# A change to a kernel

A Trainium2 kernel in Tile. Each change is traced through the code before it is run; then its result is given, and at the end why.

## The kernel

This version passes the check below. Parts that the changes do not touch are left out, as marked.

~~~python
import math
from contextlib import ExitStack
import numpy as np
import concourse.bass as bass
import concourse.tile as tile
from concourse import mybir
from concourse.masks import make_identity, make_upper_triangular
from concourse._compat import with_exitstack
F32 = mybir.dt.float32
I32 = mybir.dt.int32
AF = mybir.ActivationFunctionType
ALU = mybir.AluOpType
AX = mybir.AxisListType
ENG = mybir.EngineType
PSUM = bass.MemoryType.PSUM
DRAM = bass.MemoryType.DRAM
P = 128
B, S, D = 4, 512, 256
T = B * S
NT = T // P
TB = S // P
DC = D // P
EPS = 1e-5
ATTN = {
# ... lines 25 to 27 left out
E0, K0, F0 = 8, 2, 1024
CAP = max(1, math.ceil(math.ceil(T * K0 * 1.25) / E0))
CT = CAP // P
SLOTS = E0 * CAP
CLAMP = 10000.0
E1, K1, F1 = 15, 3, 256
E1S = E1 + 2
FC = F1 // P
PAIR = 2 * P
NPAIR = (T * K1 + E1 * (PAIR - 1)) // PAIR
ROW = D + 2
WROW = DC * 2 * F1 + 2 * FC
@with_exitstack
def decoder_kernel(ctx: ExitStack, tc: tile.TileContext, a: dict, out: bass.AP):
    nc = tc.nc
    const = ctx.enter_context(tc.tile_pool(name="const", bufs=1))
    small = ctx.enter_context(tc.tile_pool(name="small", bufs=4))
    dram = ctx.enter_context(tc.tile_pool(name="dram", bufs=1, space=DRAM))
    def after(ins, earlier, reason):
        for e in earlier:
            tc.add_manual_dep(
                ins, e.name,
                mybir.DependencyInfo(mybir.DependencyClass.Sync, mybir.DependencyReason.DATA),
                reason=reason,
            )
    x = [const.tile([P, TB, D], F32, name=f"x{b}") for b in range(B)]
    ctxT = [const.tile([P, DC, S], F32, name=f"ctxT{b}") for b in range(B)]
    def load(name, eng=None, pool=const, tag=None):
        src = a[name]
        t = pool.tile(list(src.shape), F32, name=tag or name, tag=tag or name)
        (eng or nc.sync).dma_start(t, src)
        return t
    def load_row(name, eng=None):
        src = a[name]
        t = const.tile([P, src.shape[1]], F32, name=name)
        (eng or nc.sync).dma_start(t, src.to_broadcast([P, src.shape[1]]))
        return t
    aw = {}
    def load_attention(L, names):
        for n in names:
            aw[L, n] = (load_row if n in ("bv", "bo") else load)(f"{n}{L}")
    nc.sync.dma_start(x[0], a["x"][0])
    load_attention(0, ("Wq", "bq", "mask", "bo"))
    nc.sync.dma_start(ctxT[0], a["ctxT"][0])
    load_attention(0, ("Wk", "bk", "Wv", "bv", "Wo"))
    for b in range(1, B):
        nc.sync.dma_start(x[b], a["x"][b])
        inputs = nc.sync.dma_start(ctxT[b], a["ctxT"][b]).ins
    load_attention(1, ("Wq", "Wk", "Wv", "bq", "bk", "mask", "bv", "Wo", "bo"))
    gamma, beta = load_row("gamma"), load_row("beta")
    wr0 = load("WrT0")
    mult1 = load("mult1")
    ident = const.tile([P, P], F32, name="ident")
    make_identity(nc, ident)
    upper = const.tile([P, P], F32, name="upper")
    make_upper_triangular(nc, upper, 1.0, diag=False)
    ones = const.tile([P, P], F32, name="ones")
    nc.gpsimd.memset(ones, 1.0)
    iota0 = const.tile([P, NT, E0], F32, name="iota0")
    nc.gpsimd.iota(iota0, pattern=[[0, NT], [1, E0]], base=0, channel_multiplier=0, allow_small_or_imprecise_dtypes=True)
    steps1 = const.tile([P, E1, T // PAIR], F32, name="steps1")
    nc.gpsimd.iota(steps1, pattern=[[0, E1], [PAIR, T // PAIR]], base=0, channel_multiplier=0, allow_small_or_imprecise_dtypes=True)
    earlier1 = const.tile([P, E1, E1], F32, name="earlier1")
# ... lines 91 to 93 left out
        base=0, pattern=[[1, E1], [-1, E1]], channel_multiplier=0,
    )
    pairno = const.tile([P, NPAIR, E1], F32, name="pairno")
    nc.gpsimd.iota(pairno, pattern=[[1, NPAIR], [0, E1]], base=0, channel_multiplier=0, allow_small_or_imprecise_dtypes=True)
    token1 = const.tile([P, NT, K1], I32, name="token1")
    nc.gpsimd.iota(token1, pattern=[[P, NT], [T, K1]], base=0, channel_multiplier=1)
    iota1 = const.tile([P, NT, E1], F32, name="iota1")
    nc.gpsimd.iota(iota1, pattern=[[0, NT], [1, E1]], base=0, channel_multiplier=0, allow_small_or_imprecise_dtypes=True)
    spare = const.tile([P, K0, NT], F32, name="spare")
    nc.gpsimd.iota(spare, pattern=[[T, K0], [P, NT]], base=SLOTS, channel_multiplier=1, allow_small_or_imprecise_dtypes=True)
    slots = dram.tile([SLOTS + K0 * T, D], F32, name="slots")
    yslots = dram.tile([SLOTS, D], F32, name="yslots")
    xs = dram.tile([NPAIR * PAIR, ROW], F32, name="xs")
    y1 = dram.tile([K1 * T + NPAIR * PAIR, D], F32, name="y1")
    w2s = dram.tile([E1S, P, FC * D], F32, name="w2s")
    early = ExitStack()
    w0p = early.enter_context(tc.tile_pool(name="w0p", bufs=2))
    def load_w0(e):
        w12 = w0p.tile([P, DC, 2 * F0], F32, name="w12", tag="w12")
        w3 = w0p.tile([P, F0 // P, D], F32, name="w3", tag="w3")
        nc.sync.dma_start(w12, a["W12T"][e])
        nc.sync.dma_start(w3, a["W3T"][e])
        return w12, w3
    EB = 4
    filling = ExitStack()
    zp = filling.enter_context(tc.tile_pool(name="fill", bufs=1))
    zero = zp.tile([P, 8 * D], F32, name="zero")
    nc.gpsimd.memset(zero, 0.0)
    behind = zp.tile([P, NPAIR * 2], I32, name="behind")
    nc.gpsimd.iota(behind, pattern=[[P, NPAIR * 2]], base=K1 * T, channel_multiplier=1)
    empties = []
    for i in range(2):
        empty = zp.tile([P, EB, ROW], F32, name=f"empty{i}")
        nc.gpsimd.memset(empty, 0.0)
        empties.append(empty)
    step = 8 * P
    zeros, zeros1 = [], []
    for r in range(0, SLOTS, step):
        zeros.append(
            nc.scalar.dma_start(slots[r : r + step, :].rearrange("(p k) d -> p (k d)", p=P), zero).ins
        )
        after(zeros[-1], [inputs], "loads first")
    for r in range(0, NPAIR * PAIR, EB * P):
        empty = empties[r // (EB * P) % 2]
        nc.gpsimd.tensor_copy(
            empty[:, :, D : D + 1], behind[:, r // P : r // P + EB].unsqueeze(2).bitcast(F32)
        )
        zeros1.append(
            nc.scalar.dma_start(xs[r : r + EB * P, :].rearrange("(n p) d -> p n d", p=P), empty).ins
        )
        after(zeros1[-1], [inputs], "loads first")
    def layer_norm(o, i):
        n = i.shape[1]
        mv = small.tile([P, n, 2], F32, name="mv", tag="mv")
        for k in range(n):
            st = small.tile([P, 6], F32, name="st", tag="st")
            nc.vector.bn_stats(st, i[:, k, :])
            nc.vector.bn_aggr(mv[:, k, :], st)
        ve = small.tile([P, n], F32, name="ve", tag="ve")
        nc.vector.tensor_scalar(ve, mv[:, :, 1], EPS, None, ALU.add)
        sd = small.tile([P, n], F32, name="sd", tag="sd")
        nc.scalar.activation(sd, ve, AF.Sqrt)
        r = small.tile([P, n], F32, name="r", tag="r")
        nc.vector.reciprocal(r, sd)
        t = small.tile([P, n], F32, name="t", tag="t")
        nc.vector.tensor_tensor(t, ve, r, ALU.mult)
        nc.vector.tensor_tensor(t, t, r, ALU.mult)
        nc.vector.tensor_scalar(t, t, -0.5, 1.5, ALU.mult, ALU.add)
        rs = small.tile([P, n], F32, name="rs", tag="rs")
        nc.vector.tensor_tensor(rs, r, t, ALU.mult)
        for k in range(n):
            nc.vector.tensor_scalar(
                o[:, k, :], i[:, k, :], mv[:, k, 0:1], rs[:, k : k + 1], ALU.subtract, ALU.mult
            )
    def transpose_batch(psp, o, i, tag="misc"):
        for c in range(DC):
            pt = psp.tile([P, S], F32, name="pt", tag=tag)
            for k in range(TB):
                nc.tensor.transpose(pt[:, k * P : (k + 1) * P], i[:, k, c * P : (c + 1) * P], ident)
            if c % 2 == 0:
                nc.vector.tensor_copy(o[:, c, :], pt)
            else:
                nc.scalar.copy(o[:, c, :], pt)
    def over(t, n):
        return t.unsqueeze(2).to_broadcast([P, NT, n])
    def softmax(pool, logits, n, eps=0.0):
        m = pool.tile([P, NT], F32, name="sm_max")
        nc.vector.tensor_reduce(m, logits, AX.X, ALU.max)
        pr = pool.tile([P, NT, n], F32, name="sm_probs")
        nc.vector.tensor_tensor(pr, logits, over(m, n), ALU.subtract)
        nc.scalar.activation(pr, pr, AF.Exp)
        s = pool.tile([P, NT], F32, name="sm_sum")
# ... lines 186 to 191 left out
    def largest(pool, probs, iota, n, k):
        left = pool.tile([P, NT, n], F32, name="left")
        nc.vector.tensor_copy(left, probs)
        top, chosen, index = [], [], []
        for i in range(k):
            m = pool.tile([P, NT], F32, name=f"top{i}")
            nc.vector.tensor_reduce(m, left, AX.X, ALU.max)
            at = pool.tile([P, NT, n], F32, name=f"at{i}")
            nc.vector.tensor_tensor(at, left, over(m, n), ALU.is_equal)
            nc.vector.scalar_tensor_tensor(at, at, -float(n), iota, ALU.mult, ALU.add)
            ix = pool.tile([P, NT], F32, name=f"ix{i}")
            nc.vector.tensor_reduce(ix, at, AX.X, ALU.min)
            ch = pool.tile([P, NT, n], F32, name=f"ch{i}")
# ... lines 205 to 212 left out
    LEAD = 11
    def attention(L):
        p = ATTN[L]
        H, HD, G, STEP, HELP = p["H"], p["HD"], p["G"], p["STEP"], p["HELP"]
        W = {n: aw[L, n] for n in ("Wq", "Wk", "Wv", "Wo", "bq", "bk", "bv", "bo", "mask")}
        shared = L == 0
        VR = HD + 1
        pools = ExitStack()
        ap = pools.enter_context(tc.tile_pool(name=f"at{L}", bufs=2))
        wp = pools.enter_context(tc.tile_pool(name=f"atw{L}", bufs=3))
        ps_sc = pools.enter_context(tc.tile_pool(name=f"ps_sc{L}", bufs=3, space=PSUM))
        ps_av = pools.enter_context(tc.tile_pool(name=f"ps_av{L}", bufs=1, space=PSUM))
        ps_m = pools.enter_context(tc.tile_pool(name=f"ps_m{L}", bufs=1, space=PSUM))
        negmax = []
        for s in range(2):
            t = ap.tile([P, TB, P], F32, name=f"negmax{s}", bufs=1)
            nc.gpsimd.memset(t, 0.0)
            negmax.append(t)
        vs = []
        for i in range(2):
            v = ap.tile([P, TB, H * 32], F32, name=f"v{i}", bufs=1)
            nc.gpsimd.memset(v, 0.0)
            r = v.rearrange("p t (h i) -> p (t h) i", i=32)
            if shared:
                r = v.rearrange("p t (h i) -> p (t h) i", i=64)
                for s in range(2):
                    at = s * (32 + VR) + HD
                    nc.gpsimd.memset(r[:, :, at : at + 1], 1.0)
            else:
                nc.gpsimd.memset(r[:, :, HD : HD + 1], 1.0)
            vs.append(v)
        xnT, q, k, qa, av, o, oT = {}, {}, {}, {}, {}, {}, {}
        def normalize(b):
            xn = ap.tile([P, TB, D], F32, name="xn", tag="xn", bufs=1)
            layer_norm(xn, x[b])
            nc.gpsimd.tensor_tensor(x[b], x[b], W["bo"].unsqueeze(1).to_broadcast([P, TB, D]), ALU.add)
            xnT[b] = (xn, ap.tile([P, DC, S], F32, name="xnT", tag="xnT"))
        def turn(b, c):
            xn, t = xnT[b]
            pt = ps_m.tile([P, S], F32, name="pt", tag="misc")
            for i in range(TB):
                nc.tensor.transpose(pt[:, i * P : (i + 1) * P], xn[:, i, c * P : (c + 1) * P], ident)
            (nc.vector.tensor_copy if c == 0 else nc.scalar.copy)(t[:, c, :], pt)
        def values(b, half):
            v = vs[b % 2]
            kts = range(TB) if shared else range(2 * half, 2 * half + 2)
            n = H * HD
            pv = ps_m.tile([P, len(kts), n], F32, name="pv", tag="misc")
# ... lines 261 to 284 left out
        def project(b, g, n):
            rhs = xnT[b][1] if n == "q" else ctxT[b]
            pp = ps_m.tile([P, S], F32, name="pp", tag="misc")
# ... lines 288 to 292 left out
            for s in range(2):
# ... lines 294 to 296 left out
                t = wp.tile([P, S], F32, name=n + "T", tag=n + "T", bufs=4)
                one = n == "k" and shared
                nc.scalar.activation(
                    t, pp, AF.Identity, bias=W["b" + n][:, 2 * g + s : 2 * g + s + 1],
                    scale=1.0 if one else W["mask"][:, s : s + 1],
                )
                (q if n == "q" else k)[b, g, s] = t
        def maximum(u, i):
            b, g, s = u
            qt, jj = divmod(i, 2)
            sc = ps_sc.tile([P, 2, S], F32, name="sc", tag="sc")
            for j2 in range(2):
                j = 2 * jj + j2
                nc.tensor.matmul(
                    sc[:, j2, :], q[u][32 * j : 32 * j + 32, qt * P : (qt + 1) * P],
                    k[u][32 * j : 32 * j + 32, :], start=True, stop=True,
                )
            heads = negmax[s].rearrange("p t (j i) -> p t j i", i=32)
            nc.vector.tensor_reduce(
                heads[:, qt, 2 * jj : 2 * jj + 2, HELP[s]], sc, AX.X, ALU.max, negate=True
            )
        def helper(u):
            b, g, s = u
            pt = ps_m.tile([P, S], F32, name="ptm", tag="misc")
            for qt in range(TB):
                nc.tensor.transpose(pt[:, qt * P : (qt + 1) * P], negmax[s][:, qt, :], ident)
            t = wp.tile([P, S], F32, name="qa", tag="qa", bufs=2)
            nc.vector.tensor_tensor(t, pt, q.pop(u), ALU.add)
            qa[u] = t
        es = {}
        def exponential(u, i):
            kt, jj = divmod(i, 2)
            sc = ps_sc.tile([P, 2, S], F32, name="sct", tag="sc")
            for j2 in range(2):
                j = 2 * jj + j2
                nc.tensor.matmul(
                    sc[:, j2, :], k[u][32 * j : 32 * j + 32, kt * P : (kt + 1) * P],
                    qa[u][32 * j : 32 * j + 32, :], start=True, stop=True,
                )
            t = wp.tile([P, 2, S], F32, name="es", tag="es", bufs=6)
            nc.scalar.activation(t, sc, AF.Exp, scale=p["scale"])
            es[u, kt, jj] = t
        def weigh(u, kt):
            b, g, s = u
            first, last = (s == 0, s == 1) if shared else (True, True)
            if kt == 0 and first:
                av[b, g] = ps_av.tile([P, S], F32, name="av", tag="av")
            for j in range(4):
                h = 32 * (8 * g + 2 * j + s)
                nc.tensor.matmul(
                    av[b, g][32 * j : 32 * j + 32, :], vs[b % 2][:, kt, h : h + 32],
                    es[u, kt, j // 2][:, j % 2, :],
                    start=(first and kt == 0), stop=(last and kt == TB - 1),
                )
        def divide(u):
            b, g, s = u
            avs = wp.tile([P, S], F32, name="avs", tag="avs", bufs=2)
            nc.scalar.copy(avs, av[b, g])
            def rest():
                pa = ps_m.tile([P, TB, P], F32, name="pa", tag="misc")
                for qt in range(TB):
                    nc.tensor.transpose(pa[:, qt, :], avs[:, qt * P : (qt + 1) * P], ident)
                n = 2 if shared else 1
                r = pa.rearrange("p t (j i) -> p (t j) i", i=32)[:, :, : n * VR]
                r = r.rearrange("p m (s i) -> p m s i", i=VR)
                rec = small.tile([P, TB * 4, n], F32, name="rec", tag="rec")
                nc.vector.reciprocal(rec, r[:, :, :, HD])
                if (b not in o):
                    o[b] = ap.tile([P, TB, H * HD], F32, name="o", tag="o")
                if shared:
                    nc.vector.tensor_tensor(
                        o[b].rearrange("p t (j s i) -> p (t j) s i", s=2, i=HD), r[:, :, :, :HD],
                        rec.unsqueeze(3).to_broadcast([P, TB * 4, 2, HD]), ALU.mult,
                    )
                else:
                    nc.vector.tensor_tensor(
                        o[b].rearrange("p t (g j s i) -> p t g j s i", g=G, s=2, i=HD)[:, :, g, :, s, :],
                        pa.rearrange("p t (j i) -> p t j i", i=32)[:, :, :, :HD],
                        rec.rearrange("p (t j) s -> p t (j s)", t=TB).unsqueeze(3).to_broadcast([P, TB, 4, HD]),
                        ALU.mult,
                    )
            return rest
        KO = min(P, H * HD)
        def turn_back(b, c):
            pt = ps_m.tile([P, S], F32, name="po_t", tag="misc")
            for qt in range(TB):
                nc.tensor.transpose(pt[:KO, qt * P : (qt + 1) * P], o[b][:, qt, c * KO : (c + 1) * KO], ident)
            if c == 0:
                oT[b] = ap.tile([P, G, S], F32, name="oT", tag="oT")
            nc.scalar.copy(oT[b][:KO, c, :], pt[:KO, :])
        def output(b, half):
            po = ps_m.tile([P, 2, D], F32, name="po", tag="misc")
            for i in range(2):
                qt = 2 * half + i
                for c in range(G):
                    nc.tensor.matmul(
                        po[:, i, :], oT[b][:KO, c, qt * P : (qt + 1) * P], W["Wo"][:KO, c, :],
                        start=(c == 0), stop=(c == G - 1),
                    )
            xs = x[b][:, 2 * half : 2 * half + 2, :]
            nc.vector.tensor_tensor(xs, po, xs, ALU.add)
        units = [(b, g, s) for b in range(B) for g in range(G) for s in range(2)]
        N = len(units)
        U = 2 * G
        others = []
        for b in range(B):
            at = 8 * U * b - LEAD
            others.append((at - 9, lambda b=b: normalize(b)))
            for c in range(DC):
                others.append((at - 6 + c, lambda b=b, c=c: turn(b, c)))
            for g in range(G):
                at = 8 * (U * b + 2 * g) - LEAD
                for i, n in enumerate("kq"):
                    others.append((at - 4 + i, lambda b=b, g=g, n=n: project(b, g, n)))
            at = 8 * U * b
            for half in range(1 if shared else 2):
                others.append((at - 3 + half, lambda b=b, half=half: values(b, half)))
            end = 8 * U * (b + 1)
            for c in range(G):
# ... lines 416 to 419 left out
        for n, u in enumerate(units):
            others.append((8 * n - 2, lambda u=u: helper(u)))
            if not shared or u[2] == 1:
                others.append((8 * n + 11, lambda u=u: rest.pop(u)()))
        steps = {}
        busy = set()
        for at, f in sorted(others, key=lambda x: x[0]):
            while at in busy:
                at += 1
            busy.add(at)
            steps[at] = f
        first, last = min(steps), max(max(steps), 8 * N + 12)
        with tc.manual_schedule(engines={ENG.PE, ENG.DVE, ENG.Activation}):
            for t in range(first, last + 1):
                n, i = divmod(t + LEAD, 8)
                if 0 <= n < N:
                    maximum(units[n], i)
                n, i = divmod(t, 8)
                if 0 <= n < N:
                    exponential(units[n], i)
                n, i = divmod(t - 3, 8)
                if 0 <= n < N and i % 2 == 0:
                    u = units[n]
                    weigh(u, i // 2)
                    if i == 6 and (not shared or u[2] == 1):
                        rest[u] = divide(u)
                if t in steps:
                    steps[t]()
        pools.close()
    attention(0)
    filling.close()
    with tc.tile_pool(name="m0", bufs=1) as mp:
        xn2 = mp.tile([P, NT, D], F32, name="xn2")
        logits = mp.tile([P, NT, E0], F32, name="logits")
        with tc.tile_pool(name="m0r", bufs=2) as mr, tc.tile_pool(
            name="ps_r", bufs=2, space=PSUM
        ) as ps_r, tc.tile_pool(name="ps_l", bufs=1, space=PSUM) as ps_l:
            lg = ps_l.tile([P, NT, E0], F32, name="lg")
            for b in range(B):
                xa = mr.tile([P, TB, D], F32, name="xa", tag="xa")
                layer_norm(xa, x[b])
                xb = xn2[:, b * TB : (b + 1) * TB, :]
                layer_norm(xb, xa)
                nc.gpsimd.tensor_tensor(xb, xb, gamma.unsqueeze(1).to_broadcast([P, TB, D]), ALU.mult)
                nc.gpsimd.tensor_tensor(xb, xb, beta.unsqueeze(1).to_broadcast([P, TB, D]), ALU.add)
                xbT = mr.tile([P, DC, S], F32, name="xbT", tag="xbT")
                transpose_batch(ps_r, xbT, xb)
                for k in range(TB):
                    for c in range(DC):
                        nc.tensor.matmul(
                            lg[:, b * TB + k, :], xbT[:, c, k * P : (k + 1) * P], wr0[:, c, :],
                            start=(c == 0), stop=(c == DC - 1),
                        )
            nc.vector.tensor_scalar(logits, lg, -CLAMP, CLAMP, ALU.max, ALU.min)
            def rt(name, shape=(NT, E0)):
                return mp.tile([P, *shape], F32, name=name)
            probs = softmax(mp, logits, E0, 1e-12)
            top, chosen, index = largest(mp, probs, iota0, E0, K0)
            both = rt("both")
            nc.vector.tensor_tensor(both, chosen[0], chosen[1], ALU.add)
            flat = both.rearrange("p t e -> p (t e)")
            before = ps_r.tile([P, NT, E0], F32, name="before", tag="before", bufs=1)
            nc.tensor.matmul(before.rearrange("p t e -> p (t e)"), upper, flat, start=True, stop=True)
            total = ps_r.tile([P, NT, E0], F32, name="total", tag="total", bufs=1)
# ... lines 484 to 496 left out
            for k in range(K0):
# ... lines 498 to 506 left out
                gi = mp.tile([P, NT], I32, name=f"gi{k}")
# ... lines 508 to 514 left out
                pi = mp.tile([P, NT], I32, name=f"pi{k}")
# ... lines 516 to 520 left out
            for t in range(NT):
                for k in range(K0):
# ... lines 523 to 528 left out
                    after(ins, zeros, "zeros under the rows")
                    tc.declare_no_dep(ins, group="puts", reason="disjoint rows")
                    tc.add_to_no_dep_group("puts", ins)
                    puts.append(ins)
        with tc.tile_pool(name="m0w", bufs=2) as mw, tc.tile_pool(
            name="ps_h", bufs=2, space=PSUM
        ) as ps_h, tc.tile_pool(
            name="ps_y", bufs=2, space=PSUM
        ) as ps_y, tc.tile_pool(name="ps_t", bufs=1, space=PSUM) as ps_t:
            halves = ((0, 2), (2, CT))
            NF = F0 // P
            def scale_w2(e):
                t = mw.tile([P, FC, D], F32, name="w2r", tag="w2r")
                nc.sync.dma_start(t, a["fc2T"][e])
                o = mw.tile([P, FC, D], F32, name="w2o", tag="w2o")
                for f in range(FC):
                    nc.scalar.mul(o[:, f, :], t[:, f, :], mult1[:, e, f : f + 1])
                nc.sync.dma_start(w2s[e], o.rearrange("p f d -> p (f d)"))
            for e in range(E0):
                w12, w3 = load_w0(e)
                for i in range(e * E1S // E0, (e + 1) * E1S // E0):
                    scale_w2(i)
                rows = mw.tile([P, CT, D], F32, name="rows", tag="rows")
                read = nc.scalar.dma_start(
                    rows, slots[e * CAP : (e + 1) * CAP, :].rearrange("(t p) d -> p t d", p=P)
                )
                after(read.ins, puts, "rows in the slots")
                rT = mw.tile([P, DC, CAP], F32, name="rT", tag="rT")
                for c in range(DC):
                    pt = ps_t.tile([P, 2 * S], F32, name="prt", tag="prt")
                    for i in range(CT):
                        nc.tensor.transpose(pt[:, i * P : (i + 1) * P], rows[:, i, c * P : (c + 1) * P], ident)
                    nc.vector.tensor_copy(rT[:, c, :], pt[:, :CAP])
                ysb = mw.tile([P, CT, D], F32, name="ysb", tag="ysb")
                for lo, hi in halves:
                    n = (hi - lo) * P
                    hT = mw.tile([P, NF, 3 * P], F32, name="hT", tag="hT")
                    for f in range(NF):
                        pg = ps_h.tile([P, 3 * P], F32, name="pg", tag="pg")
                        pu = ps_h.tile([P, 3 * P], F32, name="pu", tag="pu")
                        for ph, col in ((pg, f * P), (pu, F0 + f * P)):
                            for c in range(DC):
                                nc.tensor.matmul(
                                    ph[:, :n], w12[:, c, col : col + P], rT[:, c, lo * P : hi * P],
                                    start=(c == 0), stop=(c == DC - 1),
                                )
                        sg = mw.tile([P, 3 * P], F32, name="sg", tag="sg")
                        nc.scalar.activation(sg[:, :n], pg[:, :n], AF.Silu)
                        nc.vector.tensor_tensor(hT[:, f, :n], pu[:, :n], sg[:, :n], ALU.mult)
                    for i in range(lo, hi):
                        py = ps_y.tile([P, D], F32, name="py", tag="py")
# ... lines 580 to 588 left out
        with tc.tile_pool(name="m0y", bufs=8) as my:
            for t in range(NT):
                b, i = divmod(t, TB)
                for k in range(K0):
                    yr = my.tile([P, D], F32, name="yr", tag="yr")
# ... lines 594 to 604 left out
    with tc.tile_pool(name="m1", bufs=1) as mp, tc.tile_pool(name="m1w", bufs=2) as mw, tc.tile_pool(
        name="ps1", bufs=2, space=PSUM
    ) as ps1:
        routing = ExitStack()
        mr = routing.enter_context(tc.tile_pool(name="m1r", bufs=1))
        gw = load("gateT", pool=mp)
        fc2b = load("fc2b", pool=mp)
        xT = [mp.tile([P, DC, S], F32, name=f"xT{b}") for b in range(B)]
        xn1 = mr.tile([P, NT, D], F32, name="xn1")
        comb = mp.tile([P, NT, E1 + 1], F32, name="comb")
        combT = mp.tile([E1 + 1, T], F32, name="combT")
        lg = ps1.tile([P, NT, E1], F32, name="lg1", tag="py")
        for b in range(B):
            xn = xn1[:, b * TB : (b + 1) * TB, :]
            layer_norm(xn, x[b])
            transpose_batch(ps1, xT[b], xn, "pt")
            for k in range(TB):
                t = b * TB + k
                for c in range(DC):
                    nc.tensor.matmul(
                        lg[:, t, :], xT[b][:, c, k * P : (k + 1) * P], gw[:, c, :],
                        start=(c == 0), stop=(c == DC - 1),
                    )
        logits = mr.tile([P, NT, E1], F32, name="logits1")
        nc.vector.tensor_copy(logits, lg)
        probs = softmax(mr, logits, E1)
        top, chosen, _ = largest(mr, probs, iota1, E1, K1)
        picked = mr.tile([P, NT, E1], F32, name="picked")
# ... lines 633 to 636 left out
        before = ps1.tile([P, NT, E1], F32, name="before1", tag="pg")
        nc.tensor.matmul(before.rearrange("p t e -> p (t e)"), upper, flat, start=True, stop=True)
        total = ps1.tile([P, NT, E1], F32, name="total1", tag="pv")
        nc.tensor.matmul(total.rearrange("p t e -> p (t e)"), ones, flat, start=True, stop=True)
        base = mr.tile([P, NT + 1, E1], F32, name="base1")
# ... lines 642 to 644 left out
        while sh < NT + 1:
            nxt = mr.tile([P, NT + 1, E1], F32, name=f"base1_{sh}")
# ... lines 647 to 649 left out
        full = mr.tile([P, E1, T // PAIR], F32, name="full")
# ... lines 651 to 653 left out
        pairs = mr.tile([P, E1], F32, name="pairs")
        nc.vector.tensor_reduce(pairs, full, AX.X, ALU.add)
        lower = mr.tile([P, E1, E1], F32, name="lower")
# ... lines 657 to 659 left out
        first = mr.tile([P, E1], F32, name="first")
        nc.vector.tensor_reduce(first, lower, AX.X, ALU.add)
        end = mr.tile([P, E1], F32, name="end")
        nc.vector.tensor_tensor(end, first, pairs, ALU.add)
        over1 = mr.tile([P, NPAIR, E1], F32, name="over1")
# ... lines 665 to 667 left out
        pe = mr.tile([P, NPAIR], F32, name="pe")
        nc.vector.tensor_reduce(pe[:1], over1[:1], AX.X, ALU.add)
        nc.vector.tensor_scalar(pe[:1], pe[:1], float(E1 - 1), None, ALU.min)
        pei = mp.tile([P, NPAIR], I32, name="pei")
        nc.vector.tensor_copy(pei[:1], pe[:1])
        nc.vector.tensor_scalar(first, first, float(PAIR), None, ALU.mult)
        place = mr.tile([P, NT, E1], F32, name="place")
# ... lines 675 to 677 left out
        for k in range(K1):
            sel = mr.tile([P, NT, E1], F32, name=f"sel1_{k}")
            nc.vector.tensor_tensor(sel, chosen[k], place, ALU.mult)
            at = mr.tile([P, NT], F32, name=f"at1_{k}")
            nc.vector.tensor_reduce(at, sel, AX.X, ALU.add)
            pi = mr.tile([P, NT], I32, name=f"pi1_{k}")
            nc.vector.tensor_copy(pi, at)
            put1.append(pi)
        s = mr.tile([P, NT], F32, name="chosen_sum")
# ... lines 687 to 691 left out
        w1k = mr.tile([P, K1, NT], F32, name="w1k")
# ... lines 693 to 695 left out
        for t in range(NT):
            rows1 = mr.tile([P, K1, ROW], F32, name="rows1", tag="rows1", bufs=2)
# ... lines 698 to 716 left out
        for b in range(B):
            pc = ps1.tile([P, S], F32, name="pc", tag="pt")
# ... lines 719 to 723 left out
        def weights(e, tag, bufs, pool):
            w = pool.tile([P, WROW], F32, name=tag, tag=tag, bufs=bufs)
            w2 = pool.tile([P, FC * D], F32, name=tag + "2", tag=tag + "2", bufs=bufs)
            if isinstance(e, int):
                nc.sync.dma_start(w, a["w1p"][e])
                nc.sync.dma_start(w2, w2s[e])
            else:
                nc.sync.dma_start(w, a["w1p"][bass.ds(e, 1)].rearrange("o p n -> p (o n)"))
                nc.sync.dma_start(w2, w2s[bass.ds(e, 1)].rearrange("o p n -> p (o n)"))
            w1 = w[:, : DC * 2 * F1].rearrange("p (c n) -> p c n", c=DC)
            return w1, w2.rearrange("p (c n) -> p c n", c=FC), w[:, DC * 2 * F1 :]
        def hidden(aT, w1, b1, rhs, n):
            for f in range(FC):
                pg = ps1.tile([P, S], F32, name="pg1", tag="pg")
                pv = ps1.tile([P, S], F32, name="pv1", tag="pv")
# ... lines 739 to 744 left out
                gl = mw.tile([P, S], F32, name="gl", tag="gl", bufs=2)
# ... lines 746 to 749 left out
        both = [weights(E1 + i, f"ws{i}", 1, mw) for i in range(2)]
        def shared_expert(b):
            aTs = []
            for i, (w1, w2, b1) in enumerate(both):
                aT = mw.tile([P, FC, S], F32, name=f"aTs{i}", tag=f"aTs{i}", bufs=1)
                hidden(aT, w1, b1, xT[b], S)
                aTs.append((aT, w2))
            for k in range(TB):
                py = ps1.tile([P, D], F32, name="py1", tag="py")
# ... lines 759 to 765 left out
        def biases(b):
            for k in range(TB):
                t = b * TB + k
                pb = ps1.tile([P, D], F32, name="pb", tag="py")
                nc.tensor.matmul(pb, combT[:, t * P : (t + 1) * P], fc2b, start=True, stop=True)
                nc.vector.tensor_tensor(x[b][:, k, :], pb, x[b][:, k, :], ALU.add)
# ... lines 772 to 775 left out
        mq = pairpool.enter_context(tc.tile_pool(name="m1p", bufs=1))
        w1s, rows1s, rTs, aT1s = {}, {}, {}, {}
        def fetch(p):
            e = nc.sync.value_load(pei[0:1, p : p + 1], min_val=0, max_val=E1 - 1)
            w1s[p] = weights(e, "wp", 3, mq)
            rows = mq.tile([P, 2, ROW], F32, name="rows", tag="rows", bufs=5)
            read = nc.sync.dma_start(
                rows, xs[p * PAIR : (p + 1) * PAIR, :].rearrange("(s p) d -> p s d", p=P)
            )
            after(read.ins, puts1, "rows in their places")
            rows1s[p] = rows
        def turn_pair(p):
            pt = ps1.tile([P, DC, PAIR], F32, name="ptp", tag="pt")
            for c in range(DC):
                for i in range(2):
                    nc.tensor.transpose(
                        pt[:, c, i * P : (i + 1) * P], rows1s[p][:, i, c * P : (c + 1) * P], ident
                    )
            rTs[p] = mq.tile([P, DC, PAIR], F32, name="rTp", tag="rTp", bufs=2)
            nc.vector.tensor_copy(rTs[p], pt)
        def hidden_pair(p):
            w1, _, b1 = w1s[p]
            aT1s[p] = mq.tile([P, FC, PAIR], F32, name="aTp", tag="aTp", bufs=2)
            hidden(aT1s[p], w1, b1, rTs.pop(p), PAIR)
        adds = []
        def output_pair(p):
            aT, (_, w2, _), rows = aT1s.pop(p), w1s.pop(p), rows1s.pop(p)
            py = ps1.tile([P, 2, D], F32, name="pyp", tag="py")
            ysb = mq.tile([P, 2, D], F32, name="ysb1", tag="ysb1", bufs=4)
# ... lines 805 to 830 left out
        for b in range(B):
# ... lines 832 to 834 left out
            for k in range(K1):
                yr = mq.tile([P, TB, D], F32, name="yr1", tag="yr1", bufs=3)
# ... lines 837 to 842 left out
def _chunks(w, L):
    p = ATTN[L]
    w = w.reshape(-1, p["G"], 4, 2 * p["HD"])
    o = np.zeros((w.shape[0], p["G"], 4, 32), np.float32)
    o[:, :, :, : 2 * p["HD"]] = w
    return o.reshape(w.shape[0], -1)
def _units(v, L, helper):
    p = ATTN[L]
    o = np.zeros((p["G"], 2, 4, 32), np.float32)
    v = v.reshape(p["G"], 4, 2, p["HD"])
    for s in range(2):
        for r in (0, 1) if L == 0 and helper else (s,):
            o[:, s, :, r * p["STEP"] : r * p["STEP"] + p["HD"]] = v[:, :, r]
        o[:, s, :, p["HELP"][s]] = helper
    return np.ascontiguousarray(o.reshape(-1, P).T)
def _rows(w):
    return np.ascontiguousarray(w.reshape(-1, P, w.shape[1]).transpose(1, 0, 2))
def _arrays(i):
    i = {k: np.asarray(v) for k, v in i.items()}
    a = {}
    def tokens(v):
        return np.ascontiguousarray(v.reshape(B, TB, P, D).transpose(0, 2, 1, 3))
# ... lines 865 to 877 left out
    for L, (wq, wk, wv, wo, bq, bk, bv, bo) in attn.items():
# ... lines 879 to 881 left out
        a[f"bq{L}"], a[f"bk{L}"] = _units(bq, L, 0.0), _units(bk, L, 1.0)
        a[f"mask{L}"] = _units(np.ones_like(bq), L, 0.0)[:, :2]
        a[f"bv{L}"], a[f"bo{L}"] = bv[None], bo[None]
        a[f"Wo{L}"] = _rows(wo) if L else np.pad(wo, ((0, P - wo.shape[0]), (0, 0)))[:, None]
    a["gamma"], a["beta"] = i["L0_ffn_ln_gamma"][None], i["L0_ffn_ln_beta"][None]
    a["WrT0"] = _rows(i["L0_ffn_Wr"].T)
    a["W12T"] = np.ascontiguousarray(
        i["L0_ffn_W12"].transpose(0, 2, 1).reshape(E0, DC, P, 2 * F0).transpose(0, 2, 1, 3)
    )
    a["W3T"] = np.ascontiguousarray(
        i["L0_ffn_W3"].transpose(0, 2, 1).reshape(E0, F0 // P, P, D).transpose(0, 2, 1, 3)
    )
    f = {n: i[f"L1_ffn_{n}"] for n in ("fc1_w", "fc1_b", "geglu_mult", "fc2_w", "fc2_b")}
    s = {n: i[f"L1_ffn_s_{n}"] for n in f}
    w1 = np.concatenate([f["fc1_w"], s["fc1_w"].reshape(2, 2, F1, D).transpose(1, 0, 2, 3).reshape(2, 2 * F1, D)])
    b1 = np.concatenate([f["fc1_b"], s["fc1_b"].reshape(2, 2, F1).transpose(1, 0, 2).reshape(2, 2 * F1)])
    w2 = np.concatenate([f["fc2_w"], s["fc2_w"].reshape(D, 2, F1).transpose(1, 0, 2)])
    mult = np.concatenate([f["geglu_mult"], s["geglu_mult"].reshape(2, F1)])
    def parts(v, n):
        return v.reshape(E1S, -1, P, n).transpose(0, 2, 1, 3).reshape(E1S, P, -1)
# ... lines 902 to 907 left out
def kernel(**inputs):
    import concourse.bacc as bacc
    from concourse.bass_utils import run_bass_kernel_spmd
    nc = bacc.Bacc("TRN2", target_bir_lowering=False, num_devices=1)
    host = {f"in_{k}_dram": v for k, v in _arrays(inputs).items()}
    a = {k[3:-5]: nc.dram_tensor(k, v.shape, F32, kind="ExternalInput").ap() for k, v in host.items()}
    out = nc.dram_tensor("out_0_dram", (B, P, TB, D), F32, kind="ExternalOutput").ap()
    with tile.TileContext(nc) as tc:
        decoder_kernel(tc, a, out)
    r = run_bass_kernel_spmd(nc, [host], core_ids=[0])
    got = np.asarray(r.results[0]["out_0_dram"])
    return np.ascontiguousarray(got.transpose(0, 2, 1, 3).reshape(B, S, D))
~~~

## The check

Each version is built for the chip and then run in the instruction-level simulator with its race detector on. The run must end, and the outputs must be finite and agree with the reference within bounds. A version can fail by a data race, a semaphore race, a deadlock, NaN or inf, wrong values, a read of memory that it has not written, or a refusal by the build. The simulator fills memory that was never written with NaN and refuses most reads of bytes that still belong to an earlier tile. Tile gives a tile its slot at its first write; tiles of one tag take their slots in the order in which the code first writes them, while other ready work may be reordered; a deadlock over slots is found when the kernel is built.

## Change 1, to the kernel above

~~~diff
--- before.py
+++ after.py
@@ -74,7 +74,7 @@
         nc.sync.dma_start(x[b], a["x"][b])
         inputs = nc.sync.dma_start(ctxT[b], a["ctxT"][b]).ins
     load_attention(1, ("Wq", "Wk", "Wv", "bq", "bk", "mask", "bv", "Wo", "bo"))
-    gamma, beta = load_row("gamma"), load_row("beta")
+    affine0 = load("affine0")
     wr0 = load("WrT0")
     mult1 = load("mult1")
     ident = const.tile([P, P], F32, name="ident")
@@ -114,63 +114,84 @@
         nc.sync.dma_start(w12, a["W12T"][e])
         nc.sync.dma_start(w3, a["W3T"][e])
         return w12, w3
-    EB = 4
     filling = ExitStack()
     zp = filling.enter_context(tc.tile_pool(name="fill", bufs=1))
     zero = zp.tile([P, 8 * D], F32, name="zero")
     nc.gpsimd.memset(zero, 0.0)
-    behind = zp.tile([P, NPAIR * 2], I32, name="behind")
-    nc.gpsimd.iota(behind, pattern=[[P, NPAIR * 2]], base=K1 * T, channel_multiplier=1)
-    empties = []
-    for i in range(2):
-        empty = zp.tile([P, EB, ROW], F32, name=f"empty{i}")
-        nc.gpsimd.memset(empty, 0.0)
-        empties.append(empty)
-    step = 8 * P
-    zeros, zeros1 = [], []
-    for r in range(0, SLOTS, step):
+    zeros = []
+    for r in range(0, SLOTS, 8 * P):
         zeros.append(
-            nc.scalar.dma_start(slots[r : r + step, :].rearrange("(p k) d -> p (k d)", p=P), zero).ins
+            nc.sync.dma_start(slots[r : r + 8 * P, :].rearrange("(p k) d -> p (k d)", p=P), zero).ins
         )
         after(zeros[-1], [inputs], "loads first")
-    for r in range(0, NPAIR * PAIR, EB * P):
-        empty = empties[r // (EB * P) % 2]
-        nc.gpsimd.tensor_copy(
-            empty[:, :, D : D + 1], behind[:, r // P : r // P + EB].unsqueeze(2).bitcast(F32)
-        )
-        zeros1.append(
-            nc.scalar.dma_start(xs[r : r + EB * P, :].rearrange("(n p) d -> p n d", p=P), empty).ins
-        )
-        after(zeros1[-1], [inputs], "loads first")
-    def layer_norm(o, i):
+    def layer_norm(o, i, twice=False):
         n = i.shape[1]
         mv = small.tile([P, n, 2], F32, name="mv", tag="mv")
-        for k in range(n):
+        v = {}
+        def moments(k):
             st = small.tile([P, 6], F32, name="st", tag="st")
             nc.vector.bn_stats(st, i[:, k, :])
             nc.vector.bn_aggr(mv[:, k, :], st)
-        ve = small.tile([P, n], F32, name="ve", tag="ve")
-        nc.vector.tensor_scalar(ve, mv[:, :, 1], EPS, None, ALU.add)
-        sd = small.tile([P, n], F32, name="sd", tag="sd")
-        nc.scalar.activation(sd, ve, AF.Sqrt)
-        r = small.tile([P, n], F32, name="r", tag="r")
-        nc.vector.reciprocal(r, sd)
-        t = small.tile([P, n], F32, name="t", tag="t")
-        nc.vector.tensor_tensor(t, ve, r, ALU.mult)
-        nc.vector.tensor_tensor(t, t, r, ALU.mult)
-        nc.vector.tensor_scalar(t, t, -0.5, 1.5, ALU.mult, ALU.add)
-        rs = small.tile([P, n], F32, name="rs", tag="rs")
-        nc.vector.tensor_tensor(rs, r, t, ALU.mult)
-        for k in range(n):
-            nc.vector.tensor_scalar(
-                o[:, k, :], i[:, k, :], mv[:, k, 0:1], rs[:, k : k + 1], ALU.subtract, ALU.mult
+        def inverse_root(var):
+            ve = small.tile([P, n], F32, name="ve", tag="ve")
+            nc.vector.tensor_scalar(ve, var, EPS, None, ALU.add)
+            r = small.tile([P, n], F32, name="r", tag="r")
+            nc.vector.tensor_scalar(r.bitcast(I32), ve.bitcast(I32), 1, None, ALU.logical_shift_right)
+            nc.vector.tensor_scalar(r.bitcast(I32), r.bitcast(I32), -1.0, float(0x5F3759DF), ALU.mult, ALU.add)
+            t = small.tile([P, n], F32, name="t", tag="t")
+            for _ in range(3):
+                nc.vector.tensor_tensor(t, ve, r, ALU.mult)
+                nc.vector.tensor_tensor(t, t, r, ALU.mult)
+                nc.vector.tensor_scalar(t, t, -0.5, 1.5, ALU.mult, ALU.add)
+                nc.vector.tensor_tensor(r, r, t, ALU.mult)
+                yield
+            v["r"] = r
+        def factors():
+            yield from inverse_root(mv[:, :, 1])
+            rs = v["r"]
+            if twice:
+                var = small.tile([P, n], F32, name="var", tag="var")
+                nc.vector.tensor_tensor(var, mv[:, :, 1], rs, ALU.mult)
+                nc.vector.tensor_tensor(var, var, rs, ALU.mult)
+                yield from inverse_root(var)
+                both = small.tile([P, n], F32, name="rs2", tag="rs2")
+                nc.vector.tensor_tensor(both, rs, v["r"], ALU.mult)
+                rs = both
+            shift = small.tile([P, n], F32, name="shift", tag="shift")
+            nc.vector.scalar_tensor_tensor(shift, mv[:, :, 0], -1.0, rs, ALU.mult, ALU.mult)
+            v["rs"], v["shift"] = rs, shift
+            yield
+        def apply(k):
+            nc.scalar.activation(
+                o[:, k, :], i[:, k, :], AF.Identity,
+                bias=v["shift"][:, k : k + 1], scale=v["rs"][:, k : k + 1],
             )
-    def transpose_batch(psp, o, i, tag="misc"):
+        def work():
+            for k in range(n):
+                moments(k)
+                yield
+            yield from factors()
+            for k in range(n):
+                apply(k)
+                yield
+        return work()
+    def now(steps):
+        for _ in steps:
+            pass
+    def scaled(o, pt, c):
+        g, b = affine0[:, 0, c : c + 1], affine0[:, 1, c : c + 1]
+        if c % 2 == 0:
+            nc.vector.tensor_scalar(o, pt, g, b, ALU.mult, ALU.add)
+        else:
+            nc.scalar.activation(o, pt, AF.Identity, bias=b, scale=g)
+    def transpose_batch(psp, o, i, tag="misc", evict=None):
         for c in range(DC):
             pt = psp.tile([P, S], F32, name="pt", tag=tag)
             for k in range(TB):
                 nc.tensor.transpose(pt[:, k * P : (k + 1) * P], i[:, k, c * P : (c + 1) * P], ident)
-            if c % 2 == 0:
+            if evict:
+                evict(o[:, c, :], pt, c)
+            elif c % 2 == 0:
                 nc.vector.tensor_copy(o[:, c, :], pt)
             else:
                 nc.scalar.copy(o[:, c, :], pt)
@@ -220,7 +241,7 @@
         pools = ExitStack()
         ap = pools.enter_context(tc.tile_pool(name=f"at{L}", bufs=2))
         wp = pools.enter_context(tc.tile_pool(name=f"atw{L}", bufs=3))
-        ps_sc = pools.enter_context(tc.tile_pool(name=f"ps_sc{L}", bufs=3, space=PSUM))
+        ps_sc = pools.enter_context(tc.tile_pool(name=f"ps_sc{L}", bufs=6, space=PSUM))
         ps_av = pools.enter_context(tc.tile_pool(name=f"ps_av{L}", bufs=1, space=PSUM))
         ps_m = pools.enter_context(tc.tile_pool(name=f"ps_m{L}", bufs=1, space=PSUM))
         negmax = []
@@ -244,9 +265,9 @@
         xnT, q, k, qa, av, o, oT = {}, {}, {}, {}, {}, {}, {}
         def normalize(b):
             xn = ap.tile([P, TB, D], F32, name="xn", tag="xn", bufs=1)
-            layer_norm(xn, x[b])
+            xnT[b] = (xn, ap.tile([P, DC, S], F32, name="xnT", tag="xnT"))
+            yield from layer_norm(xn, x[b])
             nc.gpsimd.tensor_tensor(x[b], x[b], W["bo"].unsqueeze(1).to_broadcast([P, TB, D]), ALU.add)
-            xnT[b] = (xn, ap.tile([P, DC, S], F32, name="xnT", tag="xnT"))
         def turn(b, c):
             xn, t = xnT[b]
             pt = ps_m.tile([P, S], F32, name="pt", tag="misc")
@@ -301,19 +322,18 @@
                     scale=1.0 if one else W["mask"][:, s : s + 1],
                 )
                 (q if n == "q" else k)[b, g, s] = t
-        def maximum(u, i):
+        def maximum(u, i, j2):
             b, g, s = u
             qt, jj = divmod(i, 2)
-            sc = ps_sc.tile([P, 2, S], F32, name="sc", tag="sc")
-            for j2 in range(2):
-                j = 2 * jj + j2
-                nc.tensor.matmul(
-                    sc[:, j2, :], q[u][32 * j : 32 * j + 32, qt * P : (qt + 1) * P],
-                    k[u][32 * j : 32 * j + 32, :], start=True, stop=True,
-                )
+            j = 2 * jj + j2
+            sc = ps_sc.tile([P, S], F32, name="sc", tag="sc")
+            nc.tensor.matmul(
+                sc, q[u][32 * j : 32 * j + 32, qt * P : (qt + 1) * P], k[u][32 * j : 32 * j + 32, :],
+                start=True, stop=True,
+            )
             heads = negmax[s].rearrange("p t (j i) -> p t j i", i=32)
             nc.vector.tensor_reduce(
-                heads[:, qt, 2 * jj : 2 * jj + 2, HELP[s]], sc, AX.X, ALU.max, negate=True
+                heads[:, qt, j, HELP[s] : HELP[s] + 1], sc, AX.X, ALU.max, negate=True
             )
         def helper(u):
             b, g, s = u
@@ -324,18 +344,17 @@
             nc.vector.tensor_tensor(t, pt, q.pop(u), ALU.add)
             qa[u] = t
         es = {}
-        def exponential(u, i):
+        def exponential(u, i, j2):
             kt, jj = divmod(i, 2)
-            sc = ps_sc.tile([P, 2, S], F32, name="sct", tag="sc")
-            for j2 in range(2):
-                j = 2 * jj + j2
-                nc.tensor.matmul(
-                    sc[:, j2, :], k[u][32 * j : 32 * j + 32, kt * P : (kt + 1) * P],
-                    qa[u][32 * j : 32 * j + 32, :], start=True, stop=True,
-                )
-            t = wp.tile([P, 2, S], F32, name="es", tag="es", bufs=6)
+            j = 2 * jj + j2
+            sc = ps_sc.tile([P, S], F32, name="sct", tag="sc")
+            nc.tensor.matmul(
+                sc, k[u][32 * j : 32 * j + 32, kt * P : (kt + 1) * P], qa[u][32 * j : 32 * j + 32, :],
+                start=True, stop=True,
+            )
+            t = wp.tile([P, S], F32, name="es", tag="es", bufs=12)
             nc.scalar.activation(t, sc, AF.Exp, scale=p["scale"])
-            es[u, kt, jj] = t
+            es[u, kt, j] = t
         def weigh(u, kt):
             b, g, s = u
             first, last = (s == 0, s == 1) if shared else (True, True)
@@ -345,7 +364,7 @@
                 h = 32 * (8 * g + 2 * j + s)
                 nc.tensor.matmul(
                     av[b, g][32 * j : 32 * j + 32, :], vs[b % 2][:, kt, h : h + 32],
-                    es[u, kt, j // 2][:, j % 2, :],
+                    es[u, kt, j],
                     start=(first and kt == 0), stop=(last and kt == TB - 1),
                 )
         def divide(u):
@@ -398,10 +417,10 @@
         units = [(b, g, s) for b in range(B) for g in range(G) for s in range(2)]
         N = len(units)
         U = 2 * G
-        others = []
+        others, beside = [], []
         for b in range(B):
             at = 8 * U * b - LEAD
-            others.append((at - 9, lambda b=b: normalize(b)))
+            beside.append((at - 16, lambda b=b: normalize(b)))
             for c in range(DC):
                 others.append((at - 6 + c, lambda b=b, c=c: turn(b, c)))
             for g in range(G):
@@ -428,26 +447,35 @@
                 at += 1
             busy.add(at)
             steps[at] = f
-        first, last = min(steps), max(max(steps), 8 * N + 12)
+        along = {}
+        for at, f in beside:
+            along[at] = f
+        first, last = min(min(steps), min(along)), max(max(steps), 8 * N + 12)
+        pieces = iter(())
         with tc.manual_schedule(engines={ENG.PE, ENG.DVE, ENG.Activation}):
             for t in range(first, last + 1):
-                n, i = divmod(t + LEAD, 8)
-                if 0 <= n < N:
-                    maximum(units[n], i)
-                n, i = divmod(t, 8)
-                if 0 <= n < N:
-                    exponential(units[n], i)
+                for j2 in range(2):
+                    n, i = divmod(t + LEAD, 8)
+                    if 0 <= n < N:
+                        maximum(units[n], i, j2)
+                    n, i = divmod(t, 8)
+                    if 0 <= n < N:
+                        exponential(units[n], i, j2)
                 n, i = divmod(t - 3, 8)
                 if 0 <= n < N and i % 2 == 0:
                     u = units[n]
                     weigh(u, i // 2)
                     if i == 6 and (not shared or u[2] == 1):
                         rest[u] = divide(u)
+                if t in along:
+                    pieces = along[t]()
+                next(pieces, None)
                 if t in steps:
                     steps[t]()
         pools.close()
     attention(0)
     filling.close()
+    zeros1 = []
     with tc.tile_pool(name="m0", bufs=1) as mp:
         xn2 = mp.tile([P, NT, D], F32, name="xn2")
         logits = mp.tile([P, NT, E0], F32, name="logits")
@@ -456,14 +484,10 @@
         ) as ps_r, tc.tile_pool(name="ps_l", bufs=1, space=PSUM) as ps_l:
             lg = ps_l.tile([P, NT, E0], F32, name="lg")
             for b in range(B):
-                xa = mr.tile([P, TB, D], F32, name="xa", tag="xa")
-                layer_norm(xa, x[b])
                 xb = xn2[:, b * TB : (b + 1) * TB, :]
-                layer_norm(xb, xa)
-                nc.gpsimd.tensor_tensor(xb, xb, gamma.unsqueeze(1).to_broadcast([P, TB, D]), ALU.mult)
-                nc.gpsimd.tensor_tensor(xb, xb, beta.unsqueeze(1).to_broadcast([P, TB, D]), ALU.add)
+                now(layer_norm(xb, x[b], twice=True))
                 xbT = mr.tile([P, DC, S], F32, name="xbT", tag="xbT")
-                transpose_batch(ps_r, xbT, xb)
+                transpose_batch(ps_r, xbT, xb, evict=scaled)
                 for k in range(TB):
                     for c in range(DC):
                         nc.tensor.matmul(
@@ -537,6 +561,22 @@
         ) as ps_y, tc.tile_pool(name="ps_t", bufs=1, space=PSUM) as ps_t:
             halves = ((0, 2), (2, CT))
             NF = F0 // P
+            EB = 4
+            behind = mw.tile([P, NPAIR * 2], I32, name="behind", bufs=1)
+            nc.gpsimd.iota(behind, pattern=[[P, NPAIR * 2]], base=K1 * T, channel_multiplier=1)
+            empties = []
+            for i in range(2):
+                empty = mw.tile([P, EB, ROW], F32, name=f"empty{i}", bufs=1)
+                nc.gpsimd.memset(empty, 0.0)
+                empties.append(empty)
+            def fill(i):
+                empty = empties[i % 2]
+                nc.gpsimd.tensor_copy(
+                    empty[:, :, D : D + 1], behind[:, i * EB : (i + 1) * EB].unsqueeze(2).bitcast(F32)
+                )
+                at = xs[i * EB * P : (i + 1) * EB * P, :]
+                zeros1.append(nc.sync.dma_start(at.rearrange("(n p) d -> p n d", p=P), empty).ins)
+            fills = NPAIR * 2 // EB
             def scale_w2(e):
                 t = mw.tile([P, FC, D], F32, name="w2r", tag="w2r")
                 nc.sync.dma_start(t, a["fc2T"][e])
@@ -548,6 +588,8 @@
                 w12, w3 = load_w0(e)
                 for i in range(e * E1S // E0, (e + 1) * E1S // E0):
                     scale_w2(i)
+                for i in range(e * fills // E0, (e + 1) * fills // E0):
+                    fill(i)
                 rows = mw.tile([P, CT, D], F32, name="rows", tag="rows")
                 read = nc.scalar.dma_start(
                     rows, slots[e * CAP : (e + 1) * CAP, :].rearrange("(t p) d -> p t d", p=P)
@@ -558,7 +600,7 @@
                     pt = ps_t.tile([P, 2 * S], F32, name="prt", tag="prt")
                     for i in range(CT):
                         nc.tensor.transpose(pt[:, i * P : (i + 1) * P], rows[:, i, c * P : (c + 1) * P], ident)
-                    nc.vector.tensor_copy(rT[:, c, :], pt[:, :CAP])
+                    scaled(rT[:, c, :], pt[:, :CAP], c)
                 ysb = mw.tile([P, CT, D], F32, name="ysb", tag="ysb")
                 for lo, hi in halves:
                     n = (hi - lo) * P
@@ -616,7 +658,7 @@
         lg = ps1.tile([P, NT, E1], F32, name="lg1", tag="py")
         for b in range(B):
             xn = xn1[:, b * TB : (b + 1) * TB, :]
-            layer_norm(xn, x[b])
+            now(layer_norm(xn, x[b]))
             transpose_batch(ps1, xT[b], xn, "pt")
             for k in range(TB):
                 t = b * TB + k
@@ -883,7 +925,7 @@
         a[f"mask{L}"] = _units(np.ones_like(bq), L, 0.0)[:, :2]
         a[f"bv{L}"], a[f"bo{L}"] = bv[None], bo[None]
         a[f"Wo{L}"] = _rows(wo) if L else np.pad(wo, ((0, P - wo.shape[0]), (0, 0)))[:, None]
-    a["gamma"], a["beta"] = i["L0_ffn_ln_gamma"][None], i["L0_ffn_ln_beta"][None]
+    a["affine0"] = np.stack([i["L0_ffn_ln_gamma"], i["L0_ffn_ln_beta"]]).reshape(2, DC, P).transpose(2, 0, 1)
     a["WrT0"] = _rows(i["L0_ffn_Wr"].T)
     a["W12T"] = np.ascontiguousarray(
         i["L0_ffn_W12"].transpose(0, 2, 1).reshape(E0, DC, P, 2 * F0).transpose(0, 2, 1, 3)
~~~

### Trace

1. The hunks, in order.
- `gamma`, `beta` give way to `affine0 = load("affine0")`, a const tile.
- The zero fill of `slots` moves from the scalar queue to the sync queue. The fill of `xs` leaves this place.
- `layer_norm` becomes a generator, with a bit-trick inverse root, three Newton rounds, an optional `twice`, and a ScalarE apply. `now` and `scaled` are new, and `transpose_batch` gains `evict`.
- `ps_sc` goes from 3 to 6 buffers. `sc`/`sct` shrink from [P,2,S] to [P,S].
- `normalize` is a generator and `xnT[b]` is set first.
- `maximum` and `exponential` take `j2`; `es` goes to [P,S] with 12 buffers; `weigh` reads `es[u, kt, j]`.
- `normalize` moves from `others` at `at - 9` to `beside` at `at - 16`, and the loop advances one piece per `t`.
- In m0 there is one `layer_norm(..., twice=True)` and an evict with `scaled`. The `xs` fill is now done in `mw` by `fill(i)`.
- `rT` is evicted with `scaled`. Layer 1's norm is wrapped in `now`. The host builds `affine0`.

2. `affine0` layout. `np.stack` gives (2, 256), `reshape(2, DC, P)` gives (2, 2, 128), and `transpose(2, 0, 1)` gives (128, 2, 2). Element [p, 0, c] is gamma[c*128+p]. After a transpose, partition p of chunk c is feature c*128+p, so `affine0[:, 0, c : c + 1]` is the right [P,1] scalar. Whether the host array is made contiguous lies in the left-out tail of `_arrays`. The tile is written by the DMA in `load` before any reader.

3. `slots` zeros on the sync queue. Each carries a Sync dependency on `inputs`, an earlier DMA on the same queue, so no cycle forms. SLOTS = 8*640 = 5120 is five steps of 1024 rows. The puts still carry `after(ins, zeros, ...)`, so a completion wait orders them. Closed by that line.

4. Inverse root. Can an integer subtraction on an fp32 ALU spoil it? The shift runs alone, as a raw-bit operation, which the Trainium skill (VectorE scalar operands and raw-bit mode) gives as exact. The next instruction computes `-1.0*r + 0x5F3759DF` in fp32. At about 1.6e9 the spacing is 128, so the seed loses the low seven bits, which is negligible beside its 3.4% error. Three rounds give roughly 2e-3, 5e-6, then rounding level. The `t` formula 1.5 - 0.5*ve*r*r is right.

5. `twice`. The second variance is var*rs*rs, EPS is added again in `inverse_root`, and the product of both roots is the scale. The second mean is 0, so `shift` = -mean*rs holds. Gamma and beta now go on after the transpose. Empty slots become beta rather than 0, which is finite. Values closed as far as printed lines show.

6. PSUM in attention. Before: 3*2 + 1 + 1 = 8 banks. Now: 6*1 + 1 + 1 = 8 banks. `es`: 6*4096 = 24576 B before, 12*2048 = 24576 B now. At t = 0..3 eight `es` tiles are written, and `weigh` at t = 3 frees four; by t = 5 twelve have been written and four read. Never more than 8 are live. Matmuls of different row tiles each have their own bank. `tensor_reduce` writes [P,1] from [P,512]. No fault here.

7. `negmax`. Unit n's last maximum is at t + 11 = 8n + 7, so t = 8n - 4. `helper` is at 8n - 2 or later. Unit n+2, with the same s, begins at 8n + 5. Ordered, with Tile's tracking on top.

8. Is `xn` complete before `turn` reads it? Yields of `work()` for n = 4:
- calls 1 to 4: `moments(0)` to `moments(3)`;
- calls 5, 6, 7: the three Newton rounds, each ending in `yield`;
- call 8: `v["r"] = r`, then `shift`, then the `yield` of `factors`;
- calls 9, 10, 11, 12: `apply(0)`, `apply(1)`, `apply(2)`, `apply(3)`;
- call 13: the gpsimd add of `bo`, then the end.

9. Steps for b = 0: `at = 8 * U * b - LEAD` = -11. `beside` holds -27, and `first` = min over both = -27. At t = -27, `pieces = along[t]()` is followed by `next(pieces, None)` in the same trip, so call c falls at t = -28 + c. Call 9 is at -19, call 10 at -18, call 11 at -17 and call 12 at -16.

10. `others.append((at - 6 + c, ... turn(b, c)))` puts `turn(0, 0)` at -17 and `turn(0, 1)` at -16. Can the `busy` loop push the first one later? The other early entries are `project` at -15 and -14, `values` at -3 and `helper` at -2. The left-out lines sit under `end = 8 * U * (b + 1)`, which is at least 16 for b = 0. The sort is ascending, and -17 is the smallest key. No push occurs, so `turn(0, 0)` runs at t = -17.

11. Trip t = -17: `next(pieces, None)` issues `apply(2)`, then `steps[t]()` issues `turn(0, 0)`. Its loop `for i in range(TB)` transposes `xn[:, i, 0:128]` for i = 0, 1, 2, 3. `xn[:, 3, :]` is written only by `apply(3)` at t = -16. Does Tile repair this? It derives dependencies from the traced accesses, and at that point there is no write of `xn[:, 3, :]` to depend on; the later write only waits for the read. `manual_schedule` covers PE and Activation too. The old code ran the whole `normalize` at `at - 9`, three steps ahead, so this is new.

12. What do those bytes hold? `xn` has `bufs=1` in the `at0` pool, and b = 0 is its first tile. Nothing has written block 3 under this tile, so the PE transpose reads never-written SBUF, which the simulator holds as NaN. If unflagged, it would enter `xnT[0]` chunk 0, columns 384..511, then q and every head. `turn(0, 1)` at -16 comes after `apply(3)` and is sound.

13. For b = 1 the relative offsets are the same unless a collision in `busy` delays `turn`. Layer 1 repeats the pattern too. Spacing is 8U, at least 16, so 13 calls do finish before the next generator replaces `pieces`.

14. `fill`. NPAIR = 9969 // 256 = 38, and fills = 76 // 4 = 19. 19*512 = 9728 = 38*256 rows are all covered, since e = 7 ends at 19. `zeros1` is filled before layer 1's puts. Rewriting `empty` column D after its DMA is a tracked write-after-read. `mw` gains 2*4128 + 304 = 8560 B; the full sum cannot be formed because the attention weights' shapes are not printed.

15. Ranking. The read of `xn[:, 3, 0:128]` at t = -17, ahead of its write at t = -16, is certain on every schedule and comes at the first `turn` transpose. NaN downstream would be its consequence. The remaining places closed or stayed minor. The forecast is a read of memory never written.

Verdict before the run: it reads memory that it has not written, or goes out of bounds (chance of passing: 3 in 100).

### Result

The version produced NaN or inf.

~~~text
NonfiniteError: pt_233 has 16384 nan elements, 25%
~~~

## Trying a fix

Steps 8 to 12 found this fault. The 16384 NaN elements of `pt_233` are one 128 x 128 block of its 128 x 512, the 25% printed, as one unwritten `xn[:, 3, 0:128]` gives. `apply(3)` must be traced by trip -17, before `turn(0, 0)`, so the start moves one trip earlier.

~~~diff
--- before.py
+++ after.py
@@ -421,5 +421,5 @@
         for b in range(B):
             at = 8 * U * b - LEAD
-            beside.append((at - 16, lambda b=b: normalize(b)))
+            beside.append((at - 17, lambda b=b: normalize(b)))
             for c in range(DC):
                 others.append((at - 6 + c, lambda b=b, c=c: turn(b, c)))
~~~

The generator now starts at -28, so its twelfth call, `apply(3)`, falls at -17, and `next(pieces, None)` stands before `steps[t]()` in that trip. The same offset holds for every batch and both layers. Thirteen calls still fit the spacing of at least 16 trips, and no tile or bank is added. The remaining risk is a value or ordering fault later in the kernel, which the early NaN hid, such as in the new norm or fill. Chance of passing: 87 in 100.

The patched version passed the check.

The pass confirms that the start one trip earlier removes the NaN; the patched version was not run on a chip. It cures the fault and adds no more order than needed: `apply(3)` comes in the trip of `turn(0, 0)`, just before it, with no trip to spare. The patch gives up no part of the change, and the norm still advances one piece per trip. The printed code shows no other place to mend.

## Why change 1 failed

The rule is Tile's: it draws dependencies from the accesses in the order in which the code traces them, so a read traced before its producer has no write to wait for. Before the change, one call at `at - 9` traced the whole of `normalize`, and both `turn` calls followed it. A chip would be harmed too: the transpose would take whatever bytes SBUF holds, and later batches could read stale rows wherever `busy` does not delay `turn` (not run).

The trace in hindsight. The trace reached the real cause; the message reports its consequence, which step 12 foresaw. Steps 8 to 11 decided it. Step 15 is false where it says that the fault "comes at the first `turn` transpose": blocks 0 to 2 are written by then, so it comes at the fourth, i = 3. The pass of the patched version settles the doubts left in steps 2 and 14, the host layout of `affine0` and the space total, and supports the inverse root of step 4 within the check's bounds. Step 10 placed the left-out entries by the printed `end`, which is 16 or more for b = 0; their offsets from it are not printed, so that no push occurs rests on their not falling at -17 or before.

To carry over. When a helper becomes a generator advanced one piece per schedule step, count the calls up to the last write of the bytes that each reader takes and compare that step with the reader's, because under Tile a read traced first does not wait for the later write.
